# A change to a kernel

A Trainium2 kernel in Tile. Each change is traced through the code before it is run; then its result is given, and at the end why.

## The inputs

From the reference program:

~~~python
kernel_name = 'mk_flamingo_gated_d2_seqx_r8_10b4d6'
~~~

The reference program's inputs, by name, type and shape:

~~~text
x: float32 [4, 256, 256]
ctx_1024: float32 [4, 1601, 128]
mask_BxS2_bf1: bool [4, 1601]
g_xattn: float32 [2]
g_ffn: float32 [2]
L0_xattn_Wq: float32 [256, 256]
L0_xattn_bq: float32 [256]
L0_xattn_Wk: float32 [128, 256]
L0_xattn_bk: float32 [256]
L0_xattn_Wv: float32 [128, 256]
L0_xattn_bv: float32 [256]
L0_xattn_Wkv_dca: float32 [128, 512]
L0_xattn_bkv_dca: float32 [512]
L0_xattn_qn_w: float32 [16]
L0_xattn_qn_b: float32 [16]
L0_xattn_kn_w: float32 [16]
L0_xattn_kn_b: float32 [16]
L0_xattn_kn_dca_w: float32 [16]
L0_xattn_kn_dca_b: float32 [16]
L0_xattn_Wo: float32 [256, 256]
L0_xattn_bo: float32 [256]
L0_ffn_sw1: float32 [128, 256]
L0_ffn_swg: float32 [128, 256]
L0_ffn_sw2: float32 [256, 128]
L0_ffn_rw1: float32 [16, 128, 64]
L0_ffn_rwg: float32 [16, 128, 64]
L0_ffn_rw2: float32 [16, 64, 128]
L0_ffn_Wg: float32 [16, 256]
L0_ffn_Wdown: float32 [64, 256]
L0_ffn_Wup: float32 [256, 64]
L0_ffn_biases: float32 [16]
L1_xattn_Wq: float32 [256, 2048]
L1_xattn_Wk: float32 [128, 1024]
L1_xattn_Wv: float32 [128, 1024]
L1_xattn_Wo: float32 [2048, 256]
L1_ffn_W_up: float32 [1024, 256]
L1_ffn_W_gate: float32 [1024, 256]
L1_ffn_W_down: float32 [256, 1024]
~~~

## The kernel

This version passes the check below. Parts that the changes do not touch are left out, as marked.

~~~python
import math
from contextlib import ExitStack
import concourse.bass as bass
import concourse.tile as tile
from concourse import mybir
from concourse._compat import with_exitstack
from concourse.masks import make_identity
F32 = mybir.dt.float32
BF16 = mybir.dt.bfloat16
I32 = mybir.dt.int32
U8 = mybir.dt.uint8
AF = mybir.ActivationFunctionType
ALU = mybir.AluOpType
AX = mybir.AxisListType
PSUM = bass.MemoryType.PSUM
ORDERED = (
    mybir.EngineType.PE, mybir.EngineType.Activation, mybir.EngineType.DVE, mybir.EngineType.Pool, mybir.EngineType.SP,
)
P = 128
B, S, D = 4, 256, 256
NT = B * S // P
QT = S // P
DC = D // P
S2 = 1601
DCA = 16
NMAIN = S2 - DCA
NKT = (S2 + P - 1) // P
TAIL = S2 % P
TMAIN = TAIL - DCA
H = 16
HD0 = D // H
HG = P // HD0
HD1, NKV = 128, 8
GRP = H // NKV
E, LAT, HID, TOPK = 16, 64, 128, 8
FF = 1024
NFC = FF // P
MASKED = -1.0e30
TAKEN = -3.0e38
def chunks(n, w=512):
    return [(c, min(w, n - c)) for c in range(0, n, w)]
def bc_last(ap, n):
    return ap.unsqueeze(2).to_broadcast([ap.shape[0], ap.shape[1], n])
def bc_mid(ap, n):
    return ap.unsqueeze(1).to_broadcast([ap.shape[0], n, ap.shape[1]])
@with_exitstack
def tile_gated_cross_blocks(ctx: ExitStack, tc: tile.TileContext, a: dict, out: bass.AP):
    nc = tc.nc
    base = ctx.enter_context(tc.tile_pool(name="base", bufs=1))
    small = ctx.enter_context(tc.tile_pool(name="small", bufs=4))
    lnp = ctx.enter_context(tc.tile_pool(name="lnp", bufs=2))
    xs = []
    for t in range(NT):
        xs.append(base.tile([P, D], F32, name=f"x{t}"))
    def load_x(t, queue=nc.sync):
        queue.dma_start(out=xs[t], in_=a["x"][t * P : (t + 1) * P, :])
    xnT = [base.tile([P, DC, S], F32, name=f"xnT{b}") for b in range(B)]
    ident = base.tile([P, P], F32, name="ident")
    make_identity(nc, ident)
    ident_bf = base.tile([P, P], BF16, name="ident_bf")
    nc.vector.tensor_copy(ident_bf, ident)
    ones = base.tile([P, P], F32, name="ones")
    nc.gpsimd.memset(ones, 1.0)
    nhalf = base.tile([P, 4 * H], F32, name="nhalf")
    nc.gpsimd.memset(nhalf, -0.5)
    gate = base.tile([P, 4], F32, name="gate")
    def load_gates():
        for i, n in enumerate(("g_xattn", "g_ffn")):
            nc.sync.dma_start(out=gate[:, 2 * i : 2 * i + 2], in_=a[n].partition_broadcast(P))
    def keep_order(first, engines=ORDERED):
        last = {}
        for ins in list(nc.cur_bb.bb.instructions)[first:]:
            if ins.engine in engines:
                if ins.engine in last:
                    tc.add_manual_dep(
                        ins,
                        last[ins.engine].name,
                        mybir.DependencyInfo(mybir.DependencyClass.NoSync, mybir.DependencyReason.DATA),
                        reason="order",
                    )
                last[ins.engine] = ins
    def layernorm_T(b, pst, tag="ps_t"):
        for _ in layernorm_steps(b, pst, tag):
            pass
    def layernorm_steps(b, pst, tag="ps_t", together=None):
        mv = small.tile([P, QT, 2], F32, name="ln_mv")
        for i in range(QT):
            st = small.tile([P, 6], F32, name="ln_st")
            nc.vector.bn_stats(st, xs[b * QT + i])
            nc.vector.bn_aggr(mv[:, i, :], st)
        rstd = small.tile([P, QT], F32, name="ln_rstd")
# ... lines 92 to 94 left out
        xns = [lnp.tile([P, D], F32, name="xn") for i in range(QT)]
# ... lines 96 to 104 left out
        for i, xn in enumerate(xns):
            pt = pst.tile([P, 512], F32, name=tag)
# ... lines 107 to 113 left out
    def bcast_row(pool, name, n, queue=nc.sync):
        t = pool.tile([P, n], F32, name=f"bc_{name}")
        queue.dma_start(out=t, in_=a[name].partition_broadcast(P))
        return t
    def load(pool, name, shape, src, queue=nc.sync):
        t = pool.tile(shape, F32, name=f"w_{name}")
        queue.dma_start(out=t, in_=src)
        return t
    def load_feed_forward(space):
        at = 0
        def carve(rows, *shape):
            nonlocal at
            n = math.prod(shape)
            t = space[:rows, at : at + n]
            at += n
            names = "xyz"[: len(shape)]
            return t if len(shape) == 1 else t.rearrange(
                f"p ({' '.join(names)}) -> p {' '.join(names)}", **dict(zip(names, shape))
            )
# ... lines 133 to 151 left out
    PARTS = 3
    def select_steps():
        nc.gpsimd.memset(fw["sel"], 0.0)
        yield
        for k in range(PARTS):
            nc.gpsimd.affine_select(
                out=fw["sel"], in_=fw["sel"], pattern=[[-1, E], [0, P]], compare_op=ALU.not_equal, fill=1.0, base=-k * E,
                channel_multiplier=1,
            )
            yield
    def route(b, pst, tag, eng):
        pl = pst.tile([P, 512], F32, name=tag)
# ... lines 164 to 172 left out
        prob = small.tile([P, QT, E], F32, name="prob", bufs=1)
# ... lines 174 to 178 left out
        rank = small.tile([P, QT, E], F32, name="rank", bufs=1)
        nc.vector.tensor_tensor(rank, prob, bc_mid(fw["rbias"], QT), ALU.add)
        top = small.tile([P, QT, TOPK], F32, name="top", bufs=1)
# ... lines 182 to 188 left out
        wsel = small.tile([P, QT, E], F32, name="wsel", bufs=1)
        wsum = small.tile([P, QT], F32, name="wsum", bufs=1)
# ... lines 191 to 195 left out
        parts = small.tile([P, QT, PARTS, E], BF16, name="wparts", bufs=1)
# ... lines 197 to 201 left out
        pt = pst.tile([P, 512], F32, name=tag)
# ... lines 203 to 212 left out
    NS, HS, W = H // 4, 4, 32
    VW = HD0 + 1
    HW = H // 2
    KPAD = NKT * P
    NG = 4
    KH = (NMAIN + 2 * NG - 1) // (2 * NG)
    KG = 2 * KH
    GROUPS = [(g * KG, min(KG, NMAIN - g * KG)) for g in range(NG)]
    kt_stack = ExitStack()
    ktp = kt_stack.enter_context(tc.tile_pool(name="kt", bufs=1))
    kTs_f = [ktp.tile([P, 4 * KPAD], F32, name=f"kT{i}") for i in range(2)]
    with ExitStack() as ph:
        began = len(nc.cur_bb.bb.instructions)
        wp = ph.enter_context(tc.tile_pool(name="l0w", bufs=1))
        fix = ph.enter_context(tc.tile_pool(name="l0x", bufs=1))
        hp = ph.enter_context(tc.tile_pool(name="l0h", bufs=1))
        qp = ph.enter_context(tc.tile_pool(name="l0q", bufs=2))
        lp = ph.enter_context(tc.tile_pool(name="l0last", bufs=1))
        ep = ph.enter_context(tc.tile_pool(name="l0e", bufs=5))
        ps_s = ph.enter_context(tc.tile_pool(name="l0ps_s", bufs=3, space=PSUM))
        ps_g = ph.enter_context(tc.tile_pool(name="l0ps_g", bufs=3, space=PSUM))
        ps_o = ph.enter_context(tc.tile_pool(name="l0ps_o", bufs=1, space=PSUM))
        ps_m = ph.enter_context(tc.tile_pool(name="l0ps_m", bufs=1, space=PSUM))
        kTs = [t[:, : 2 * KPAD].rearrange("p (c k) -> p c k", c=2) for t in kTs_f]
        sq = kTs_f[0][:, 2 * KPAD : 2 * KPAD + 2 * NG * KG].rearrange("p (c k) -> p c k", c=2)
        def bank(pool):
            return pool.tile([P, 512], F32, name="ps_s" if pool is ps_s else "ps_g")
        vps = [fix.tile([P, NKT, H * VW + W - VW], F32, name=f"vp{i}") for i in range(2)]
        ctxs = {}
        def load_context(b, g, queue=nc.sync):
            if b not in ctxs:
                ctxs[b] = fix.tile([P, NMAIN], F32, name="ctx0", bufs=2)
            k0, n = GROUPS[g]
            queue.dma_start(out=ctxs[b][:, k0 : k0 + n], in_=a["ctxT"][:, b, k0 : k0 + n])
        nc.scalar.preload_act_table_set("natural_log_exp_and_others")
        wkv = lp.tile([P, 2 * D], F32, name="w_first")
        brow = wp.tile([1, 2 * D], F32, name="brow")
# ... lines 250 to 262 left out
        NB = B * DCA
        cd = lp.tile([P, NB], F32, name="cd")
        bdca = lp.tile([NB, 2 * D], F32, name="bdca")
        bkv = lp.tile([NB, 2 * D], F32, name="bkv")
        def load_rest():
            wdca = lp.tile([P, 2 * D], F32, name="w_first")
            nc.sync.dma_start(out=wdca, in_=a["Wkv_dca"])
            nc.sync.dma_start(out=cd.rearrange("p (b k) -> p b k", b=B), in_=a["ctxT"][:, :, NMAIN:])
            nc.sync.dma_start(out=bdca, in_=a["bkv_dca"].partition_broadcast(NB))
            for i, n in enumerate(("L0_xattn_bk", "L0_xattn_bv")):
                nc.sync.dma_start(out=bkv[:, i * D : (i + 1) * D], in_=a[n].partition_broadcast(NB))
            for n in ("kn_dca_w", "kn_dca_b"):
                hn[n] = bcast_row(wp, f"L0_xattn_{n}", HD0)
            load_gates()
            for t in range(QT, 2 * QT):
                load_x(t)
            for g in range(NG):
                load_context(1, g)
            wo = load(wp, "wo0", [P, DC, D], a["L0_xattn_Wo"].rearrange("(c p) n -> p c n", p=P))
            bo = bcast_row(wp, "L0_xattn_bo", D)
            for t in range(2 * QT, NT):
                load_x(t)
            return wdca, wo, bo
        bmask = wp.tile([P, HW], F32, name="bmask")
        last_row = wp.tile([P, HW], F32, name="last_row")
        m15 = wp.tile([P, 1], F32, name="m15")
        n15 = wp.tile([P, 1], F32, name="n15")
        hsum = wp.tile([P, 2, 2, W], F32, name="hsum")
        hsel = wp.tile([P, 2, 2, NG, W], F32, name="hsel")
        sel = wp.tile([P, 2, 2, P], F32, name="sel0")
# ... lines 293 to 306 left out
        nc.vector.reduce_sum(m15, last_row, axis=AX.X)
# ... lines 308 to 316 left out
        qps = [fix.tile([P, QT, HS, W], F32, name=f"qp{i}") for i in range(2)]
        for t in qps:
            nc.gpsimd.memset(t, 0.0)
        def zero_padding(t):
            nc.gpsimd.memset(t[:, : NKT - 1, H * VW :], 0.0)
            nc.gpsimd.memset(t[:, NKT - 1], 0.0)
            ones_col = t[:, :, : H * VW].rearrange("p t (h e) -> p t h e", e=VW)[:, :, :, HD0]
            nc.gpsimd.memset(ones_col[:, : NKT - 1], 1.0)
            nc.gpsimd.memset(ones_col[:TMAIN, NKT - 1], 1.0)
        wk = wp.tile([P, 2, P], F32, name="wk")
        wv = wp.tile([P, D], F32, name="wv")
        kbias = wp.tile([P, 2], F32, name="kbias")
        rbias = wp.tile([P, 2], F32, name="rbias")
        w3, b3 = (x.rearrange("p (h e) -> p h e", e=2 * HD0) for x in (wkv, brow))
        def center(dst, src):
            n, g = src.shape[0], src.shape[1]
            sm = small.tile([P, 2 * H], F32, name="cen", bufs=2)[:n, :g]
            nc.vector.reduce_sum(sm, src, axis=AX.X)
            nc.vector.tensor_scalar_mul(sm, sm, 1.0 / HD0)
            nc.vector.tensor_tensor(dst, src, bc_last(sm, HD0), ALU.subtract)
        def log_root(v, y):
            nc.scalar.activation(y, v, AF.Ln)
            nc.scalar.activation(y, y, AF.Exp, scale=-0.5)
        def newton(v, y, t):
            nc.vector.tensor_tensor(t, y, y, ALU.mult)
            nc.vector.scalar_tensor_tensor(t, t, -0.5, v, ALU.mult, ALU.mult)
            nc.vector.scalar_tensor_tensor(v, t, 1.5, y, ALU.add, ALU.mult)
        kdb = [wp.tile([P, DC, HG, DCA], F32, name=f"kdb{b}") for b in range(B)]
        vdb = [wp.tile([P, DC, HG, HD0], F32, name=f"vdb{b}") for b in range(B)]
        def prepare_last():
            rep = lp.tile([NB, B, HG, DCA], F32, name="rep")
# ... lines 348 to 351 left out
            pm = ps_m.tile([P, 512], F32, name="ps_m")
            nc.tensor.matmul(pm[:NB], lhsT=cd, rhs=wdca, start=True, stop=True)
            kv = lp.tile([NB, 2 * D], F32, name="kvd")
            nc.scalar.copy(kv, pm[:NB])
            kd = lp.tile([NB, H, HD0], F32, name="kd")
            vd = lp.tile([NB, H, HD0], F32, name="vd")
# ... lines 358 to 362 left out
            v, y, t = (lp.tile([NB, H], F32, name=f"d_{k}") for k in "vyt")
# ... lines 364 to 367 left out
            sqd = lp.tile([NB, H, HD0], F32, name="sqd")
# ... lines 369 to 379 left out
            pt = ps_m.tile([P, 512], F32, name="ps_m")
# ... lines 381 to 386 left out
            kdT = lp.tile([P, DC, NB], F32, name="kdT")
# ... lines 388 to 394 left out
            for b in range(0, B, 2):
                pv = ps_m.tile([P, 512], F32, name="ps_m")
# ... lines 397 to 404 left out
                vs = lp.tile([P, 2, DC, HG, HD0], F32, name="vs")
# ... lines 406 to 410 left out
        PREPARE_SMALL = (True, False, False, False, False, True, True, True)
        def key_product(b, c, g, ps):
            k0, n = GROUPS[g]
            nc.tensor.matmul(ps[:, :n], lhsT=wk[:, c], rhs=ctxs[b][:, k0 : k0 + n], start=True, stop=True)
        def key_square(c, g, ps):
            k0, n = GROUPS[g]
            nc.scalar.activation(sq[:, c, k0 : k0 + n], ps[:, :n], AF.Square, bias=kbias[:, c : c + 1])
        def key_raw(b, c, g, ps, eng):
            k0, n = GROUPS[g]
            dst = kTs[b % 2][:, c, k0 : k0 + n]
            if eng is nc.scalar:
                nc.scalar.activation(dst, ps[:, :n], AF.Identity, bias=rbias[:, c : c + 1], scale=n15)
            else:
                eng.tensor_scalar(dst, ps[:, :n], n15, rbias[:, c : c + 1], ALU.mult, ALU.add)
        def key_project(b, c, g):
            ps = ps_m.tile([P, 512], F32, name="ps_m")
            key_product(b, c, g, ps)
            key_square(c, g, ps)
            key_raw(b, c, g, ps, nc.scalar)
        roots = {}
        def key_roots(b):
            v, y, t = (hp.tile([P, KH], F32, name=f"r_{k}") for k in "vyt")
            roots[b] = v
            pm = ps_m.tile([P, 512], F32, name="ps_m")
# ... lines 435 to 453 left out
            yield
        def key_scale(b, c, half, pool=None):
            pair = [bank(pool or ps_g) for i in range(2)]
            for h in range(2):
# ... lines 458 to 467 left out
        def value_project(b, t0, pool=None):
            pm = ps_m.tile([P, 512], F32, name="ps_m") if pool is None else bank(pool)
            pm = pm.rearrange("p (k n) -> p k n", k=2)
            m, n = (2, P) if t0 < NKT - 1 else (1, TMAIN)
            for k in range(m):
                k0 = (t0 + k) * P
                nc.tensor.matmul(pm[:n, k], lhsT=ctxs[b][:, k0 : k0 + n], rhs=wv, start=True, stop=True)
            nc.scalar.copy(
                vps[b % 2][:n, t0 : t0 + m, : H * VW].rearrange("p k (h e) -> p k h e", e=VW)[:, :, :, :HD0],
                pm[:n, :m].rearrange("p k (h e) -> p k h e", e=HD0),
            )
        VALUES = range(0, NKT, 2)
        qraw = fix.tile([P, QT, H, HD0], F32, name="qraw")
        q3 = qraw.rearrange("p i h d -> p (i h) d")
        kbs = [fix.tile([P, QT, H, HD0], F32, name=f"kb{i}") for i in range(2)]
        qcs = [fix.tile([P, QT, H], F32, name=f"qc{i}") for i in range(2)]
        heads = fix.tile([P, QT, D], F32, name="heads")
        lasts = fix.tile([P, QT, D], F32, name="lasts")
        def norm_steps(b):
            steps = layernorm_steps(b, None, None, together=turn_tokens)
            return steps
        def turn_tokens(b, xns):
            pt = ps_m.tile([P, 512], F32, name="ps_m")
            for i, xn in enumerate(xns):
                for c in range(DC):
                    k = i * DC + c
                    nc.tensor.transpose(pt[:, k * P : (k + 1) * P], xn[:, c * P : (c + 1) * P], ident)
            nc.scalar.copy(
                xnT[b].rearrange("p c (i t) -> p i c t", i=QT), pt.rearrange("p (i c t) -> p i c t", i=QT, c=DC)
            )
        def query_project(b):
            pm = ps_m.tile([P, QT, D], F32, name="ps_m")
            for i in range(QT):
                for c in range(DC):
                    nc.tensor.matmul(
                        pm[:, i], lhsT=xnT[b][:, c, i * P : (i + 1) * P], rhs=wq[:, c, :], start=c == 0, stop=c == DC - 1
                    )
            nc.vector.tensor_tensor(qraw.rearrange("p i h d -> p i (h d)"), pm, bc_mid(bq, QT), ALU.add)
        def query_steps(b, eng):
            kb = kbs[b % 2].rearrange("p i h d -> p (i h) d")
            sqq = hp.tile([P, QT * H, HD0], F32, name="sqq")
            v, y, t = (small.tile([P, QT * H], F32, name=f"q_{k}", bufs=1) for k in "vyt")
# ... lines 510 to 529 left out
        def last_tokens(b):
            tiles = [(i, c) for i in range(QT) for c in range(DC)]
            pt = ps_m.tile([P, 512], F32, name="ps_m")
# ... lines 533 to 536 left out
            qd = hp.tile([P, 512], F32, name="qd", bufs=2)
            nc.scalar.copy(qd, pt)
            yield
            pm = ps_m.tile([P, 512], F32, name="ps_m")
# ... lines 541 to 549 left out
            mx = small.tile([P, QT * H], F32, name="d_mx", bufs=1)
            nc.vector.tensor_reduce(mx, s3, AX.X, ALU.max)
            pd = hp.tile([P, QT * H, DCA], F32, name="pd")
# ... lines 553 to 556 left out
            sm = small.tile([P, QT * H], F32, name="d_sm", bufs=1)
# ... lines 558 to 561 left out
            pt = ps_m.tile([P, 512], F32, name="ps_m")
# ... lines 563 to 566 left out
            pdT = hp.tile([P, QT * H, DCA], F32, name="pd").rearrange("p h k -> p (h k)")
            nc.scalar.copy(pdT, pt)
            yield
            pm = ps_m.tile([P, 512], F32, name="ps_m")
# ... lines 571 to 580 left out
        LAST_SMALL = (True, True, False, False, True, True)
        slabs = [(b, s) for b in range(B) for s in range(NS)]
        def heads_of(t, s):
            c, par = divmod(s, 2)
            return t[:, :, c * HW + par : (c + 1) * HW : 2]
        def stage_queries(u):
            b, s = slabs[u]
            kb = heads_of(kbs[b % 2], s)
            at = s % 2 * HD0
            dst = qps[s % 2][:, :, :, at : at + HD0]
            nc.gpsimd.memset(dst[:, :, :, HD0 - 1], 0.0)
            nc.gpsimd.tensor_tensor(
                dst[:, :, :, : HD0 - 1], kb[:, :, :, : HD0 - 1],
                kb[:, :, :, HD0 - 1 :].to_broadcast([P, QT, HS, HD0 - 1]), ALU.subtract,
            )
        turned = {}
        def turn_queries(u, k):
            pt = ps_m.tile([P, 512], F32, name="ps_m")
            for i in range(QT):
                nc.tensor.transpose(
                    pt[:, i * P : (i + 1) * P], qps[slabs[u][1] % 2][:, i].rearrange("p h e -> p (h e)"), ident
                )
            t = turned[u, k] = qp.tile([P, S], F32, name="qT0", bufs=5)
            nc.scalar.copy(t, pt[:, :S])
        CW0, NCH = 453, 4
        CLAST = NMAIN - (NCH - 1) * CW0
        greatest_of = {}
        def greatest_tile(u, n, i, r, pool=None):
            b, s = slabs[u]
            if u not in greatest_of:
                greatest_of[u] = small.tile([P, QT, HS, NCH], F32, name="mxs", bufs=2)
# ... lines 612 to 632 left out
        GREATEST = [(n, i) for n in range(NCH - 1) for i in range(QT)] + [(NCH - 1, 0)]
        HALF_SLAB = len(GREATEST)
        def shift(u):
            b, s = slabs[u]
            at = s % 2 * HD0 + HD0 - 1
            mx = small.tile([P, QT, HS], F32, name="mx0", bufs=2)
            nc.vector.tensor_reduce(mx, greatest_of.pop(u), AX.X, ALU.max)
            qc = heads_of(qcs[b % 2], s)
            nc.vector.tensor_tensor(mx, mx, qc, ALU.add)
            nc.vector.tensor_tensor(qps[s % 2][:, :, :, at], qc, mx, ALU.subtract)
        PAIRS = [(j, min(2, NKT - j)) for j in range(0, NKT, 2)]
        TILES = [(j, nj, r) for j, nj in PAIRS for r in (0, 2)]
        SLOTS = len(TILES)
        made = {}
        def attend_tile(u, k):
# ... lines 648 to 661 left out
            def exponentials():
                e = made[u, j, r] = ep.tile([P, 2, 512], F32, name="e")
                for k, ps in enumerate(pair):
                    nc.scalar.activation(e[:, k, : nj * S], ps[:, : nj * S], AF.Exp)
            return exponentials
        summed = {}
        def weigh(u, t):
            b, s = slabs[u]
            if t == 0:
                summed[u] = ps_o.tile([P, 512], F32, name="ps_o")
            j, jj = t // 2 * 2, t % 2
            for r in (0, 2):
                for k in range(2):
                    h = s // 2 * HW + 2 * (r + k) + s % 2
                    nc.tensor.matmul(
                        summed[u][(r + k) * W : (r + k + 1) * W, :S],
                        lhsT=vps[b % 2][:, t, h * VW : h * VW + W],
                        rhs=made[u, j, r][:, k, jj * S : (jj + 1) * S],
                        start=t == 0,
                        stop=t == NKT - 1,
                    )
            if jj == 1 or t == NKT - 1:
                for r in (0, 2):
                    del made[u, j, r]
        oTs = {}
        def take(u):
            oTs[u] = qp.tile([P, S], F32, name="oT", bufs=1)
            nc.scalar.copy(oTs[u], summed.pop(u)[:, :S])
        def put_heads(u):
            b, s = slabs[u]
            oT = oTs.pop(u)
            pt = ps_m.tile([P, 512], F32, name="ps_m")
            for i in range(QT):
                nc.tensor.transpose(pt[:, i * P : (i + 1) * P], oT[:, i * P : (i + 1) * P], ident)
            o4 = pt[:, : QT * P].rearrange("p (i h e) -> p i h e", i=QT, e=W)
            rs = small.tile([P, QT, HS], F32, name="rs0", bufs=2)
            nc.vector.reciprocal(rs, o4[:, :, :, HD0])
            dst = heads_of(heads.rearrange("p i (h d) -> p i h d", d=HD0), s)
            nc.vector.tensor_tensor(
                dst, o4[:, :, :, :HD0], rs.unsqueeze(3).to_broadcast([P, QT, HS, HD0]), ALU.mult
            )
            if s == NS - 1:
                nc.gpsimd.tensor_tensor(heads, heads, lasts, ALU.add)
        aoT = {}
        def turn_heads(b):
            pt = ps_m.tile([P, 512], F32, name="ps_m")
            for k in range(QT * DC):
                i, c = divmod(k, DC)
                nc.tensor.transpose(pt[:, k * P : (k + 1) * P], heads[:, i, c * P : (c + 1) * P], ident)
            aoT[b] = hp.tile([P, QT, DC, P], F32, name="aoT0")
            nc.scalar.copy(aoT[b].rearrange("p i c t -> p (i c t)"), pt)
        def out_project(b):
            pm = ps_m.tile([P, QT, D], F32, name="ps_m")
            for i in range(QT):
                for c in range(DC):
                    nc.tensor.matmul(pm[:, i], lhsT=aoT[b][:, i, c, :], rhs=wo[:, c, :], start=c == 0, stop=c == DC - 1)
            y = hp.tile([P, QT, DC, P], F32, name="aoT0").rearrange("p i c t -> p i (c t)")
            nc.vector.tensor_tensor(y, pm, bc_mid(bo, QT), ALU.add)
            for i in range(QT):
                t = b * QT + i
                nc.gpsimd.tensor_scalar(y[:, i], y[:, i], gate[:, 0:1], None, ALU.mult)
                nc.gpsimd.tensor_tensor(xs[t], xs[t], y[:, i], ALU.add)
        plan, taken = {}, set()
        def place(slot, step):
            plan.setdefault(slot, []).append(step)
        def book(slot, step, parity=1):
            while slot in taken or slot % 2 != parity:
                slot += 1
            taken.add(slot)
            place(slot, step)
            return slot
        def once(it):
            return lambda: next(it, None)
        def chain(at, steps, takes, gap=1, **kw):
            for small_tile in takes:
                if small_tile:
                    at = book(at + gap, once(steps), **kw)
                else:
                    at += gap
                    place(at, once(steps))
            return at
        LEAD = 4
        CATCH_UP = {1: 2, 3: 0, 5: 2, 7: 0}
        BATCH = NS * SLOTS
        for u in range(len(slabs)):
            at = u * SLOTS
            if u + 2 < len(slabs):
                place(at + 4, lambda u=u: stage_queries(u + 2))
                book(at + 8, lambda u=u: turn_queries(u + 2, 0), parity=0)
            if u + 1 < len(slabs):
                book(at + 10, lambda u=u: turn_queries(u + 1, 1), parity=0)
            if u > 0:
                place(at, lambda u=u: take(u - 1))
                done = book(at + 2, lambda u=u: put_heads(u - 1), parity=0)
                if u % NS == 0:
                    at = book(done + 3, lambda u=u: turn_heads(u // NS - 1))
                    book(at + 1, lambda u=u: out_project(u // NS - 1))
        def plan_norm(b, at):
            steps = norm_steps(b)
            place(at, once(steps))
            place(at + 2, once(steps))
            return book(at + 4, once(steps), parity=0)
        def squash_gates():
            nc.scalar.activation(gate, gate, AF.Exp, scale=2.0)
            yield
            nc.vector.tensor_scalar(gate, gate, 1.0, None, ALU.add)
            nc.vector.reciprocal(gate, gate)
            nc.vector.tensor_scalar(gate, gate, -2.0, 1.0, ALU.mult, ALU.add)
            yield
        chain(13, squash_gates(), (False, False))
        for half in range(2):
            place(9 + 2 * half, lambda half=half: key_scale(0, 1, half))
        last = last_tokens(0)
        book(0, once(last))
        prepared = chain(16, prepare_last(), PREPARE_SMALL, gap=2)
        assert chain(prepared, last, LAST_SMALL[1:]) < BATCH
        for b in range(1, B):
            base = (b - 1) * BATCH
            at = plan_norm(b, base)
            at = book(at + 1, lambda b=b: query_project(b))
            asked = chain(at, query_steps(b, nc.gpsimd), (False,) * 9)
            at = base + 1
            for g in range(NG):
                for c in range(2):
                    at = book(at, lambda b=b, c=c, g=g: key_project(b, c, g))
            at = chain(at, key_roots(b), (True, False, False, False))
            for k, (c, half) in enumerate((c, half) for c in range(2) for half in range(2)):
                place(at + 2 + 2 * k, lambda b=b, c=c, half=half: key_scale(b, c, half))
            assert at + 4 < base + 3 * SLOTS - LEAD
            last = last_tokens(b)
            book(asked + 2, once(last))
            for t0 in VALUES:
                at = book(at + 1, lambda b=b, t0=t0: value_project(b, t0))
            assert at < base + BATCH
            assert chain(base + BATCH + SLOTS + 6, last, LAST_SMALL[1:]) < base + 2 * BATCH
            plan_norm(b - 1, b * BATCH + 20)
        for b in range(2, B):
            for g in range(NG):
                place((b - 2) * BATCH + 3 * SLOTS + 8 + g, lambda b=b, g=g: load_context(b, g))
        base = (B - 1) * BATCH
        place(base + 1, lambda: load_feed_forward(kTs_f[0]))
        for n, slot in enumerate((8, 22, 36)):
            chain(base + slot, route(n, ps_m, "ps_m", nc.gpsimd), (True, False, False, False, False, True))
        steps = select_steps()
        for k in range(4):
            place(base + 20 + 8 * k, once(steps))
        ln0, qs0, kr0 = norm_steps(0), query_steps(0, nc.vector), key_roots(0)
        wqh, bqh = wq.rearrange("p c (h e) -> p (c h) e", e=HD0), bq.rearrange("p (h e) -> p h e", e=HD0)
        krow = wp.tile([1, 2, P], F32, name="krow")
        center(wk.rearrange("p c (h e) -> p (c h) e", e=HD0), w3[:, :, :HD0])
        center(krow.rearrange("p c (h e) -> p (c h) e", e=HD0), b3[:, :, :HD0])
        nc.scalar.copy(wv.rearrange("p (h e) -> p h e", e=HD0), w3[:, :, HD0:])
        wdca, wo, bo = load_rest()
        next(ln0)
        pt = ps_m.tile([P, 512], F32, name="ps_m")
# ... lines 817 to 820 left out
        pb = ps_m.tile([P, 512], F32, name="ps_m")
        for c in range(2):
            nc.tensor.matmul(pb[:, c : c + 1], lhsT=krow[:, c], rhs=ones[:1, :1], start=True, stop=True)
        nc.vector.tensor_copy(kbias, pb[:, :2])
        nc.vector.tensor_scalar(rbias, kbias, n15, m15, ALU.mult, ALU.add)
        zero_padding(vps[0])
        def first_keys(g):
            pair = [bank((ps_s, ps_g)[c]) for c in range(2)]
            for c in range(2):
                key_product(0, c, g, pair[c])
            for c in range(2):
                key_square(c, g, pair[c])
                key_raw(0, c, g, pair[c], nc.vector if c == 0 or g % 2 else nc.scalar)
        first_keys(0)
        next(ln0)
        first_keys(1)
        next(ln0)
        center(wqh, wqh)
        center(bqh, bqh)
        first_keys(2)
        query_project(0)
        first_keys(3)
        next(qs0)
        for n in ("qn_w", "qn_b"):
            nc.gpsimd.tensor_scalar(hn[n], hn[n], HD0**-0.5, None, ALU.mult)
        next(kr0)
        next(qs0)
        next(kr0)
        next(qs0)
        values = iter(VALUES)
        value_project(0, next(values))
        value_project(0, next(values), ps_s)
        next(qs0)
        for _ in kr0:
            pass
        for _ in range(3):
            next(qs0)
        key_scale(0, 0, 0, ps_s)
        stage_queries(0)
        stage_queries(1)
        turn_queries(0, 0)
        key_scale(0, 0, 1, ps_g)
        turn_queries(1, 0)
        todo = {(u, r): list(GREATEST) for u in range(len(slabs)) for r in (0, 2)}
        def next_greatest(u, r, pool=None):
            greatest_tile(u, *todo[u, r].pop(0), r, pool)
            if not todo[u, 0] and not todo[u, 2]:
                shift(u)
        for k in range(2 * HALF_SLAB):
            next_greatest(0, k % 2 * 2, (ps_s, ps_g)[k % 2])
            if k == 3:
                for _ in qs0:
                    pass
            if k % 4 == 2 and k < 12:
                value_project(0, next(values))
        for t0 in values:
            value_project(0, t0, ps_s)
        turn_queries(0, 1)
        nc.gpsimd.memset(kTs[1][:, :, NMAIN:], 0.0)
        zero_padding(vps[1])
        ahead = [u for u in range(1, len(slabs)) for k in range(2 * HALF_SLAB)]
        for u, (b, s) in enumerate(slabs):
            for k in range(SLOTS):
# ... lines 884 to 886 left out
                exponentials()
                if u == 0 and k in CATCH_UP:
                    next_greatest(ahead.pop(0), CATCH_UP[k])
                if k % 2 == 0:
                    for t in (k - 2, k - 1):
                        if t >= 0:
                            weigh(u, t)
                    if k == 0 and u > 0:
                        weigh(u - 1, NKT - 1)
                for step in plan.pop(u * SLOTS + k, []):
                    step()
            turned.pop((u, 1))
            turned.pop((u, 0))
        u = len(slabs) - 1
        weigh(u, NKT - 1)
        take(u)
        put_heads(u)
        turn_heads(B - 1)
        out_project(B - 1)
        assert not plan and not ahead
        for _ in layernorm_steps(B - 1, ps_m, "ps_m"):
            pass
        keep_order(began)
    TQ, SETS = 32, 4
    KS = (S2 + SETS - 1) // SETS
    NB1 = (KS + TQ - 1) // TQ
    KP = NB1 * TQ
    CW = (SETS - 1) * KS + KP
    l1_stack = ExitStack()
    l1w = l1_stack.enter_context(tc.tile_pool(name="l1w", bufs=1, side="right"))
    ctxT = [l1w.tile([P, CW], F32, name=f"ctxT{b}") for b in range(B)]
    aq = l1w.tile([P, DC, H, P], F32, name="aq")
    vo = l1w.tile([P, H, D], F32, name="vo")
    masks, gates, contexts = {}, {}, {}
    def prepare_ctx(b, pst, tag):
        cx = contexts[b] = l1w.tile([P, NB1, P], F32, name="cx1", bufs=2)
        for g0 in range(0, NB1, 4):
            n = min(4, NB1 - g0)
            cg = l1w.tile([P, 4, SETS, TQ], F32, name="cg")
# ... lines 926 to 931 left out
            pt = pst.tile([P, 512], F32, name=tag)
# ... lines 933 to 936 left out
    def prepare_mask(b):
        m8 = l1w.tile([P, S2], U8, name="m8")
        nc.sync.dma_start(out=m8, in_=a["mask"][b].partition_broadcast(P))
        ms = l1w.tile([P, KS], U8, name="ms")
# ... lines 941 to 947 left out
        masks[b] = l1w.tile([P, KS], F32, name="mk", bufs=2)
        nc.gpsimd.tensor_scalar(masks[b], ms, 1.0, -MASKED, ALU.subtract, ALU.mult)
        some = small.tile([P, 1], F32, name="some", bufs=2)
        nc.vector.tensor_reduce(some, m8, AX.X, ALU.max)
        gates[b] = small.tile([P, 1], F32, name="gate_b", bufs=2)
        nc.vector.tensor_tensor(gates[b], some, gate[:, 1:2], ALU.mult)
        yield
    with ExitStack() as ph:
# ... lines 956 to 960 left out
        fp = ph.enter_context(tc.tile_pool(name="l1f", bufs=1))
        ft = ph.enter_context(tc.tile_pool(name="l1ft", bufs=2))
        wo1 = fp.tile([P, H, D], F32, name="wo1")
# ... lines 964 to 978 left out
        ep = ph.enter_context(tc.tile_pool(name="ep", bufs=2))
        hold = ph.enter_context(tc.tile_pool(name="hold", bufs=1))
        ps_h = ph.enter_context(tc.tile_pool(name="f0ps_h", bufs=2, space=PSUM))
        ps_w = ph.enter_context(tc.tile_pool(name="f0ps_w", bufs=1, space=PSUM))
        ps_acc = ph.enter_context(tc.tile_pool(name="f0ps_acc", bufs=1, space=PSUM))
        ps_x = ph.enter_context(tc.tile_pool(name="f0ps_x", bufs=2, space=PSUM))
        def fold_steps():
            for kv in range(NKV):
                cols = slice(kv * HD1, (kv + 1) * HD1)
                for r in range(GRP):
                    h = kv * GRP + r
                    pt = ps_x.tile([P, 512], F32, name="ps_x")
                    for c in range(DC):
                        nc.tensor.transpose(pt[:, c * P : (c + 1) * P], wq1[:, c, h * HD1 : (h + 1) * HD1], ident)
                    if r == 0:
                        for i, w in enumerate((wk1, wv1)):
                            nc.tensor.transpose(pt[:, (DC + i) * P : (DC + i + 1) * P], w[:, cols], ident)
                        kvT = ft.tile([P, 2, P], F32, name="kvT")
                        nc.scalar.copy(kvT.rearrange("p i c -> p (i c)"), pt[:, DC * P :])
                    qwT = ft.tile([P, DC, P], F32, name="qwT")
# ... lines 999 to 1002 left out
                    pm = ps_x.tile([P, 512], F32, name="ps_x")
# ... lines 1004 to 1011 left out
        def squared_relu_times(dst, pg, pv, pw=None):
            g = ep.tile([P, 512], F32, name="relu_g")
            nc.scalar.activation(g, pg, AF.Relu)
            g2 = g
            if pw is not None:
                g2 = ep.tile([P, 512], F32, name="wgt_g")
                nc.vector.tensor_tensor(g2, pw, g, ALU.mult)
            t1 = ep.tile([P, 512], F32, name="val_g")
            nc.vector.tensor_tensor(t1, pv, g, ALU.mult)
            nc.gpsimd.tensor_tensor(dst, t1, g2, ALU.mult)
        HALF = 512
        HB = HALF // S
        xlT, shT, accT, sums = {}, {}, {}, {}
        def from_x(half, ps, w, m):
            for k in range(HB):
                for c in range(DC):
                    nc.tensor.matmul(
                        ps[:m, k * S : (k + 1) * S],
                        lhsT=w[:, c, :],
                        rhs=xnT[half * HB + k][:, c, :],
                        start=c == 0,
                        stop=c == DC - 1,
                    )
        def latent(half):
            pl = ps_h.tile([P, 512], F32, name="ps_v")
            from_x(half, pl, wdown.rearrange("p c i l -> p c (i l)"), 2 * LAT)
            xlT[half] = hold.tile([2 * LAT, HALF], F32, name=f"xlT{half}")
            nc.scalar.copy(xlT[half], pl)
        def shared(half):
            pv = ps_h.tile([P, 512], F32, name="ps_v")
            pg = ps_h.tile([P, 512], F32, name="ps_g")
            from_x(half, pv, sw1, HID)
            from_x(half, pg, swg, HID)
            shT[half] = hold.tile([HID, HALF], F32, name=f"shT{half}")
            squared_relu_times(shT[half], pg, pv)
        def expert(half, e):
            pg = ps_h.tile([P, 512], F32, name="ps_g")
            pv = ps_h.tile([P, 512], F32, name="ps_v")
            pw = ps_w.tile([P, 512], F32, name="ps_w")
            nc.tensor.matmul(pv, lhsT=rwv[:LAT, e, :], rhs=xlT[half][:LAT], start=True, stop=True)
            nc.tensor.matmul(pg, lhsT=rwv[LAT:, e, :], rhs=xlT[half][LAT:], start=True, stop=True)
            nc.tensor.matmul(
                pw, lhsT=sel[:, e, :], rhs=wT[:, half * HALF : (half + 1) * HALF], start=True, stop=True
            )
            hT = ep.tile([HID, HALF], F32, name="hT", bufs=6)
            squared_relu_times(hT, pg, pv, pw)
            return hT
        def add_pair(half, e, hTs):
            if e == 0:
                sums[half] = ps_acc.tile([P, 512], F32, name="ps_a")
            for i, hT in enumerate(hTs):
                nc.tensor.matmul(
                    sums[half][i * LAT : (i + 1) * LAT], lhsT=rw2[:, e + i, :], rhs=hT, start=e == 0, stop=e == E - 2
                )
            if e == E - 2:
                accT[half] = hold.tile([2 * LAT, HALF], F32, name="accT")
                nc.scalar.copy(accT[half], sums[half])
        def out_tile(half, i):
            t = half * HALF // P + i
            py = ps_x.tile([P, 512], F32, name="ps_x")
            nc.tensor.matmul(py[:, :D], lhsT=shT[half][:, i * P : (i + 1) * P], rhs=sw2, start=True, stop=False)
            nc.tensor.matmul(py[:, :D], lhsT=accT[half][:, i * P : (i + 1) * P], rhs=wup, start=False, stop=True)
            nc.vector.scalar_tensor_tensor(xs[t], py[:, :D], gate[:, 2:3], xs[t], ALU.mult, ALU.add)
        beside = {}
        def follow(steps, slots):
            for slot in slots:
                beside.setdefault(slot, []).append(lambda: next(steps, None))
# ... lines 1079 to 1089 left out
        shared(0)
        waiting = None
        for k, (half, e) in enumerate((half, e) for half in range(2) for e in range(0, E, 2)):
            hTs = []
            for i in range(2):
                hTs.append(expert(half, e + i))
                for step in beside.pop(2 * k + i, []):
                    step()
            if waiting is not None:
                add_pair(*waiting)
            waiting = (half, e, hTs)
        for step in beside.pop(32):
# ... lines 1102 to 1111 left out
    f1 = ctx.enter_context(tc.tile_pool(name="f1", bufs=1))
    with ExitStack() as ph:
        TT = S // TQ
        ps_sc = ph.enter_context(tc.tile_pool(name="l1ps_sc", bufs=4, space=PSUM))
        ps_m = ph.enter_context(tc.tile_pool(name="l1ps_m", bufs=2, space=PSUM))
        ps_o = ph.enter_context(tc.tile_pool(name="l1ps_o", bufs=1, space=PSUM))
        ps_y = ph.enter_context(tc.tile_pool(name="l1ps_y", bufs=1, space=PSUM))
        began = len(nc.cur_bb.bb.instructions)
        fix = ph.enter_context(tc.tile_pool(name="l1x", bufs=1))
        sp = ph.enter_context(tc.tile_pool(name="l1s", bufs=3))
        ap = ph.enter_context(tc.tile_pool(name="l1a", bufs=1))
        FC = 512
        NC = DC * FF // FC
        names = ("W_upT", "W_gateT", "W_downT")
        signs = [f1.tile([P, DC * FF], BF16, name=f"sign{i}") for i in range(3)]
        scales = f1.tile([P, 3], F32, name="scales")
        xps = [f1.tile([P, PARTS, DC, 2 * S], BF16, name=f"xp{i}") for i in range(2)]
        def quantise():
# ... lines 1130 to 1132 left out
            def fetch(k):
                i, j = todo[k % len(todo)]
                w = got[k] = ap.tile([P, FC], F32, name="w_q", bufs=2)
                n = rows[i].shape[2]
                for c0 in range(0, FC, min(n, FC)):
                    c, at = divmod(j * FC + c0, n)
                    m = min(n, FC)
                    nc.sync.dma_start(out=w[:, c0 : c0 + m], in_=rows[i][:, c, at : at + m])
            asum = small.tile([P, len(todo)], F32, name="asum", bufs=1)
# ... lines 1142 to 1147 left out
            total = small.tile([P, 3], F32, name="asum3", bufs=1)
            nc.vector.reduce_sum(total, asum.rearrange("p (i j) -> p i j", j=NC), axis=AX.X)
            pm = ps_m.tile([P, 512], F32, name="ps_m")
            nc.tensor.matmul(pm[:, :3], lhsT=ones, rhs=total, start=True, stop=True)
            nc.vector.tensor_scalar(scales, pm[:, :3], 1.0 / (D * FF), 1e-8, ALU.mult, ALU.add)
            hi = small.tile([P, 3], F32, name="qhi", bufs=1)
            nc.vector.tensor_scalar_mul(hi, scales, 0.5)
            lo = small.tile([P, 3], F32, name="qlo", bufs=1)
            nc.vector.tensor_scalar_mul(lo, scales, -0.5)
            yield
            for k, (i, j) in enumerate(todo):
# ... lines 1159 to 1161 left out
                below = ap.tile([P, FC], F32, name="q_dn")
# ... lines 1163 to 1167 left out
        def token_parts(b):
            dst = xps[b // 2][:, :, :, b % 2 * S : (b % 2 + 1) * S]
            nc.scalar.copy(dst[:, 0], xnT[b])
            yield
            nc.gpsimd.tensor_tensor(xnT[b], xnT[b], dst[:, 0], ALU.subtract)
            yield
            nc.scalar.copy(dst[:, 1], xnT[b])
            yield
            nc.gpsimd.tensor_tensor(dst[:, 2], xnT[b], dst[:, 1], ALU.subtract)
            yield
        prs = [fix.tile([P, TT, KP], F32, name=f"pr{i}") for i in range(3)]
        pTs = [fix.tile([P, TT, KP], F32, name=f"pT{i}") for i in range(2)]
        for t in prs:
            nc.gpsimd.memset(t[:, :, KS:], 0.0)
        po = ps_o.tile([P, 2, S], F32, name="ps_o")
        queries, found, factor_of, outs, ys = ({} for _ in range(5))
        def project(u):
            b, h = units[u]
            queries[u] = sp.tile([P, S], F32, name="qT1")
            pm = ps_m.tile([P, 512], F32, name="ps_m")
            for c in range(DC):
                nc.tensor.matmul(pm[:, :S], lhsT=aq[:, c, h, :], rhs=xnT[b][:, c, :], start=c == 0, stop=c == DC - 1)
            nc.scalar.copy(queries[u], pm[:, :S])
        def scores(u, t):
            b, h = units[u]
            if t == 0:
                found[u] = sp.tile([P, 2, TT], F32, name="nm1")
            ps = ps_sc.tile([P, 512], F32, name="ps_sc")
# ... lines 1196 to 1207 left out
        def exponentials(u, t):
            p = prs[u % 3][:, t, :KS]
            nc.scalar.activation(
                p, p, AF.Exp, bias=found[u][:, 0, t : t + 1], scale=-1.0, accum_out=found[u][:, 1, t : t + 1]
            )
        QUEUES = (nc.sync, nc.scalar)
        def weigh_sets(u):
            by_query = sp.tile([TQ, SETS, 2, TT], F32, name="bq", bufs=2)
# ... lines 1216 to 1218 left out
            low = sp.tile([TQ, TT], F32, name="low", bufs=2)
            nc.vector.tensor_reduce(low, by_query[:, :, 0].rearrange("p a t -> p t a"), AX.X, ALU.min)
            w = sp.tile([TQ, SETS, TT], F32, name="ws", bufs=2)
# ... lines 1222 to 1224 left out
            part = sp.tile([TQ, SETS, TT], F32, name="part", bufs=2)
# ... lines 1226 to 1229 left out
            factors = sp.tile([P, TT], F32, name="rs1")
# ... lines 1231 to 1234 left out
        def multiply(u):
            factors = factor_of.pop(u)
            for half in range(2):
                ts = slice(half * HALF, (half + 1) * HALF)
                p = prs[u % 3][:, ts, :KS]
                nc.gpsimd.tensor_tensor(p, p, bc_last(factors[:, ts], KS), ALU.mult)
        HALF = TT // 2
        def turn(u, half):
            ts = slice(half * HALF, (half + 1) * HALF)
            nc.vector.transpose(
                pTs[u % 2][:, ts].rearrange("p t k -> p (t k)"), prs[u % 3][:, ts].rearrange("p t k -> p (t k)")
            )
        def attend(u, k):
            b, h = units[u]
            nc.tensor.matmul(
                po[:, u % 2],
                lhsT=contexts[b][:, k, :],
                rhs=pTs[u % 2].rearrange("p t (k q) -> p t k q", q=TQ)[:, :, k, :],
                start=k == 0,
                stop=k == NB1 - 1,
            )
        def take(u):
            outs[u] = sp.tile([P, S], F32, name="ao1", bufs=2)
            nc.scalar.copy(outs[u], po[:, u % 2])
        def project_out(u):
            b, h = units[u]
            if h == 0:
                ys[b] = ps_y.tile([P, QT, D], F32, name="ps_y")
            for i in range(QT):
                nc.tensor.matmul(
                    ys[b][:, i],
                    lhsT=outs[u][:, i * P : (i + 1) * P],
                    rhs=vo[:, h, :],
                    start=(h, i) == (0, 0),
                    stop=(h, i) == (H - 1, QT - 1),
                )
        def add_out(b):
            for i in range(QT):
                t = b * QT + i
                nc.vector.scalar_tensor_tensor(xs[t], ys[b][:, i], gates[b], xs[t], ALU.mult, ALU.add)
        units = [(b, h) for b in range(B) for h in range(H)]
        plan = {}
        def place(beat, *steps):
            plan.setdefault(beat, []).extend(steps)
        def once(it):
            return lambda: next(it, None)
        BETWEEN, AFTER = range(2)
# ... lines 1282 to 1284 left out
            norm = layernorm_steps(b, ps_m, "ps_m")
# ... lines 1286 to 1303 left out
        EARLY = {1: (3, 4), 2: (5, 6)}
# ... lines 1305 to 1345 left out
    with ExitStack() as ph:
        hp = ph.enter_context(tc.tile_pool(name="f1h", bufs=3))
        op = ph.enter_context(tc.tile_pool(name="f1o", bufs=2))
        ps_u = ph.enter_context(tc.tile_pool(name="f1ps_u", bufs=2, space=PSUM))
        ps_g = ph.enter_context(tc.tile_pool(name="f1ps_g", bufs=2, space=PSUM))
        ps_y = ph.enter_context(tc.tile_pool(name="f1ps_y", bufs=2, space=PSUM))
        wu, wgt = (w.rearrange("p (c n) -> p c n", c=DC) for w in signs[:2])
        wd = signs[2].rearrange("p (f n) -> p f n", f=NFC)
        back = small.tile([P, 1], F32, name="back", bufs=1)
# ... lines 1355 to 1357 left out
        def make(half, f):
            pu = ps_u.tile([P, 512], F32, name="ps_u")
            pg = ps_g.tile([P, 512], F32, name="ps_g")
# ... lines 1361 to 1370 left out
            act = op.tile([P, 512], F32, name="silu")
            nc.scalar.activation(act, pu, AF.Silu, scale=scales[:, 0:1])
            h = op.tile([P, 512], F32, name="hidden")
            nc.vector.tensor_tensor(h, pg, act, ALU.mult)
            hs = hidden[half, f] = hp.tile([P, PARTS, 512], BF16, name="hs")
# ... lines 1376 to 1379 left out
        def add(half, f):
            hs = hidden.pop((half, f))
            for i in range(4):
                if f == 0 and i % 2 == 0:
                    pair = ps_y.tile([P, 2, D], F32, name=f"ps_y{i}")
                    sums[i], sums[i + 1] = pair[:, 0], pair[:, 1]
                for n in range(PARTS):
                    nc.tensor.matmul(
                        sums[i],
                        lhsT=hs[:, n, i * P : (i + 1) * P],
                        rhs=wd[:, f, :],
                        start=(f, n, i % 2) == (0, 0, 0),
                        stop=(f, n, i % 2) == (NFC - 1, PARTS - 1, 1),
                    )
            if f == NFC - 1:
                for i in range(4):
                    t = half * 4 + i
                    yo = op.tile([P, D], F32, name="yo")
                    nc.vector.scalar_tensor_tensor(yo, sums[i], back, xs[t], ALU.mult, ALU.add)
                    nc.sync.dma_start(out=out[t * P : (t + 1) * P, :], in_=yo)
# ... lines 1400 to 1407 left out
_AS_IS = [
# ... lines 1409 to 1414 left out
def kernel(**inputs):
# ... lines 1416 to 1435 left out
    for name, v in laid.items():
        v = _np.ascontiguousarray(v)
        arrays[f"in_{name}_dram"] = v
        aps[name] = nc.dram_tensor(f"in_{name}_dram", v.shape, _mybir.dt.from_np(v.dtype), kind="ExternalInput").ap()
    out = nc.dram_tensor("out_0_dram", (B * S, D), _mybir.dt.float32, kind="ExternalOutput").ap()
# ... lines 1441 to 1445 left out
~~~

## The check

Each version is built for the chip and then run in the instruction-level simulator with its race detector on. The run must end, and the outputs must be finite and agree with the reference within bounds. A version can fail by a data race, a semaphore race, a deadlock, NaN or inf, wrong values, a read of memory that it has not written, or a refusal by the build. The simulator fills memory that was never written with NaN and refuses most reads of bytes that still belong to an earlier tile. Tile gives a tile its slot at its first write; tiles of one tag take their slots in the order in which the code first writes them, while other ready work may be reordered; a deadlock over slots is found when the kernel is built.

## Change 1, to the kernel above

~~~diff
--- before.py
+++ after.py
@@ -812,29 +812,32 @@
         center(krow.rearrange("p c (h e) -> p (c h) e", e=HD0), b3[:, :, :HD0])
         nc.scalar.copy(wv.rearrange("p (h e) -> p h e", e=HD0), w3[:, :, HD0:])
         wdca, wo, bo = load_rest()
+        def first_products(g):
+            pair = [bank((ps_s, ps_g)[c]) for c in range(2)]
+            for c in range(2):
+                key_product(0, c, g, pair[c])
+            return pair
+        def first_keys(g, pair=None):
+            pair = pair or first_products(g)
+            for c in range(2):
+                key_square(c, g, pair[c])
+                key_raw(0, c, g, pair[c], nc.vector if c == 0 or g % 2 else nc.scalar)
+        first = first_products(0)
+        pb = ps_m.tile([P, 512], F32, name="ps_m")
+        for c in range(2):
+            nc.tensor.matmul(pb[:, c : c + 1], lhsT=krow[:, c], rhs=ones[:1, :1], start=True, stop=True)
+        nc.vector.tensor_copy(kbias, pb[:, :2])
+        nc.vector.tensor_scalar(rbias, kbias, n15, m15, ALU.mult, ALU.add)
+        zero_padding(vps[0])
+        first_keys(0, first)
+        next(ln0)
+        first_keys(1)
         next(ln0)
         pt = ps_m.tile([P, 512], F32, name="ps_m")
         for k in range(4):
             c, h = divmod(k, 2)
             nc.tensor.transpose(pt[:, k * P : (k + 1) * P], hsel[:, c, h].rearrange("p g w -> p (g w)"), ident)
         nc.scalar.copy(sel.rearrange("p c h q -> p (c h q)"), pt)
-        pb = ps_m.tile([P, 512], F32, name="ps_m")
-        for c in range(2):
-            nc.tensor.matmul(pb[:, c : c + 1], lhsT=krow[:, c], rhs=ones[:1, :1], start=True, stop=True)
-        nc.vector.tensor_copy(kbias, pb[:, :2])
-        nc.vector.tensor_scalar(rbias, kbias, n15, m15, ALU.mult, ALU.add)
-        zero_padding(vps[0])
-        def first_keys(g):
-            pair = [bank((ps_s, ps_g)[c]) for c in range(2)]
-            for c in range(2):
-                key_product(0, c, g, pair[c])
-            for c in range(2):
-                key_square(c, g, pair[c])
-                key_raw(0, c, g, pair[c], nc.vector if c == 0 or g % 2 else nc.scalar)
-        first_keys(0)
-        next(ln0)
-        first_keys(1)
-        next(ln0)
         center(wqh, wqh)
         center(bqh, bqh)
         first_keys(2)
~~~

### Trace

1. The diff, hunk by hunk.
   - Added `first_products(g)`: takes one `ps_s` bank and one `ps_g` bank and issues two `key_product` matmuls.
   - `first_keys(g, pair=None)`: same squares and raws, with products optional.
   - `first = first_products(0)` now comes before the `pb` block (`ps_m`, one slot), `kbias`, `rbias` and `zero_padding(vps[0])`.
   - `first_keys(0, first)`, `next(ln0)`, `first_keys(1)`, `next(ln0)` follow.
   - The `pt` block (`ps_m`, `hsel` to `sel`) moves from before `pb` to after the third `next(ln0)`.

2. `ln0` step count. Before: `next(ln0)` stood once before `pt` (the hunk's context line after `load_rest()`), then once after `first_keys(0)` and once after `first_keys(1)`, three in all. After: the diff shows one context `next(ln0)` between the added block and `pt`. The added block contains `first_keys(0, first)`, `next(ln0)`, `first_keys(1)`, then the context `next(ln0)`. That makes two calls. Is a step lost?

3. Recount from the printed lines. Old: `wdca, wo, bo = load_rest()`, `next(ln0)`, `pt`..., `first_keys(0)`, `next(ln0)`, `first_keys(1)`, `next(ln0)`, `center(wqh, wqh)`. Three calls. The removed lines hold two of them; the added lines hold one; the context holds one. New total before `query_project(0)`: two. The later code (`first_keys(2)`, `query_project(0)`, `first_keys(3)`, `next(qs0)`) has no further `next(ln0)`. Also, `ln0` appears nowhere else in the printed driver code.

4. How many steps does `layernorm_steps` have? Its yields lie in omitted lines 92 to 94, 96 to 104 and 107 to 113. `plan_norm` calls `once(steps)` three times: at `at`, `at + 2`, and `book(at + 4, ..., parity=0)`. The last is booked as the one that needs a `ps_m` tile, so it should be the `turn_tokens` step. The old driver also used bare `next(ln0)` three times, which did not raise `StopIteration`, so at least three yields exist. For b = 1..3 `plan_norm` supplies exactly three calls before `query_project(b)`, which reads `xnT[b]`.

5. Could `turn_tokens` already run within two calls? Statistics and `rstd` come first; the `xns` normalisation follows; then `together` turns them. If it ran in the second call, the third would do nothing, yet bare `next` would still need a third yield. The booked parity belongs to steps using `ps_m` (as with `turn_queries`, `put_heads`), and of the three only the third is booked. The printed evidence puts the writes to `xnT[b]` in the third call; the exact yields are hidden.

6. Consequence. `query_project(0)` reads `xnT[0][:, c, i * P : (i + 1) * P]` as `lhsT` for each i, c. `xnT[0]` is from `base`, bufs=1, named `xnT0`, and its only writers printed are `turn_tokens` through `norm_steps`. With two steps, no instruction has written it. Here a read with no earlier write is of unwritten memory. The later `plan_norm(b - 1, b * BATCH + 20)` with b = 1 writes `xnT[0]` only at slot `BATCH + 20`, long after.

7. The product-before-bias move. `key_product(0, c, 0, ...)` reads `wk[:, c]`, written by `center(wk...)` earlier, and `ctxs[0]`, loaded in omitted lines 250 to 262 as before. `pair[0]` sits in `ps_s` (3 slots) and `pair[1]` in `ps_g` (3 slots). `key_square` reads `kbias` and `key_raw` reads `rbias`, both still written before `first_keys(0, first)`. KG = 2·KH with KH = (1585 + 7)//8 = 199, so KG = 398 columns, within 512. This closes.

8. `ps_m` order. New: `pb`, later `pt`; each is drained (`tensor_copy` to `kbias`, `scalar.copy` to `sel`) before the next taker. With one slot, `keep_order` records program order per engine: the PE writes `pb`, the Vector engine reads it, then the PE writes `pt`. No cycle arises. The `pb` matmuls read `krow`, centred earlier, and `ones`, set at the start.

9. `sel` moved later. Its reader is the omitted body of `key_scale`; `key_scale(0, 0, 0, ps_s)`, its first call, comes after `kr0` has run out, later than the new `pt`. `hsel` is prepared above in unchanged lines. This closes. `m15` and `n15` for `rbias` are also prepared in unchanged lines.

10. Is `first_keys(1)` after one ln step harmful? It uses `ctxs[0]`, `wk`, and the same banks rotated; `keep_order` keeps the sequence. It closes.

11. Weighing: steps 2 and 3 depend on the call before `pt` being the context line. The diff shows `wdca, wo, bo = load_rest()` followed by added lines, so the old call after it is the context `next(ln0)` following the added `first_keys(1)`, and the two later ones are removed. The count is two, certain. The forecast is a read of `xnT[0]` by `query_project(0)` before any write, on every schedule; the residual doubt is the hidden yield positions.

Verdict before the run: it reads memory that it has not written, or goes out of bounds (chance of passing: 5 in 100).

### Result

The version read memory that it had not written, or went out of bounds.

~~~text
RuntimeError: Attempt to read data for sbuf tensor xnT0_72 (id: 14) accessed memory that's uninitialized
~~~

## Trying a fix

Steps 2, 3 and 6 already found it: the change leaves two `next(ln0)` calls of three. `xnT0_72` is `xnT[0]`, which `query_project(0)` reads before any write. The missing call goes before `first_keys(0, first)`, so `kbias`, `rbias` and the early products still come first.

~~~diff
--- before.py
+++ after.py
@@ -830,4 +830,5 @@
         nc.vector.tensor_scalar(rbias, kbias, n15, m15, ALU.mult, ALU.add)
         zero_padding(vps[0])
+        next(ln0)
         first_keys(0, first)
         next(ln0)
~~~

Three `next(ln0)` calls again precede `query_project(0)`, with the same steps around `first_keys(0)` and `first_keys(1)` as in the passing kernel. The third step likely takes the single `ps_m` slot, now between `pb` and `pt`; each of these is read out before the next writer, so no cycle should arise. `sel` is still written before `next(kr0)`. The remaining risk is a second fault hidden by the first, in left-out lines. Chance of passing: 92 in 100.

The patched version passed the check.

The pass confirms that a third `next(ln0)` writes `xnT[0]` in time, and that the moved products, `pb` and `pt` hold beside it. It does not show in which step each left-out yield lies, and the patched version was not run on a chip. The patch cures the fault and keeps the early products and the moved `pb` and `pt` blocks. It gives up one thing: `first_keys(0, first)` no longer comes ahead of every step of `ln0`. The call could also stand before `center(wqh, wqh)`.

## Why change 1 failed

The message reports a breach of the rule that bytes must be written before they are read. By the code, a generator emits its writes only when it is advanced. Three calls of `next(ln0)` ahead of `query_project(0)` protected these lines before the change. A chip run was not made; by the code the failing version would project stale SBUF contents as queries for batch 0.

The trace in hindsight. The forecast was right. Steps 2 and 3 decided it by counting three calls before the change and two after; step 6 carried that to `query_project(0)`.

Step 1 is false in "after the third `next(ln0)`": the new code has two calls there, and `pt` follows the second. Step 3 is false in "appears nowhere else": the line `ln0, qs0, kr0 = norm_steps(0), query_steps(0, nc.vector), key_roots(0)` makes `ln0`, which changes no count. Step 6 is false in "its only writers printed are `turn_tokens`": `token_parts` also writes it, with `nc.gpsimd.tensor_tensor(xnT[b], xnT[b], dst[:, 0], ALU.subtract)`, though far later. Step 6 is also false in "only at slot `BATCH + 20`": `plan_norm` places its first step there, and books the third, which by step 5 writes `xnT[0]`, at `BATCH + 24` or later.

Steps 4 and 5 inferred the yield positions from `plan_norm`; the failure after two calls and the pass of the patched version after three agree with them. Step 9 rested on left-out lines for the readers of `sel` and the writers of `hsel` and `n15`.

To carry over. When a reordering moves `next(...)` calls of a generator that emits instructions, count the calls before and after, and check that the step which writes a tile still precedes its first reader.
